# Multi-head attention over convolved projections, then normalised gated units

A Trainium2 kernel in raw Bass, and a series of changes to it. Each change is traced through the code, then its result is given.

The token attention part uses five engine queues; the tensor, scalar and vector queues run `B + 1` iterations of `STEPS` = 24 steps. The tensor engine computes scores for the row maxima (`scores`), transposed scores (`scores_T`) and, two steps later, the products with the values (`apply`). The scalar engine exponentiates the transposed scores into `probs`, a ring of `RING` slots; the vector engine reduces the maxima, the gpsimd engine helps to split q and k into parts, and the sync queue moves most of the replicated parts. Semaphores such as `st_full`, `p_ready`, `pv_done` and `pv_copied` order the queues, each counting one kind of event across all batches. The result goes through `hall` into the normalised gated units, which reuse four PSUM slots.

## The inputs

The reference program's inputs, by name, type and shape:

~~~text
x: float32 [8, 750, 128]
L0_tok_WQ: float32 [3, 128, 128]
L0_tok_WK: float32 [3, 128, 128]
L0_tok_WV: float32 [3, 128, 128]
L0_tok_BQ: float32 [128]
L0_tok_BK: float32 [128]
L0_tok_BV: float32 [128]
L0_attn_expand: float32 [128, 544]
L0_attn_project: float32 [256, 128]
L0_attn_position_bias_mult: float32 []
L0_ffn_router_w: float32 [64, 128]
L0_ffn_w1: float32 [512, 128]
L0_ffn_b1: float32 [512]
L0_ffn_w2: float32 [128, 512]
L0_ffn_b2: float32 [128]
~~~

## The kernel

This version passes the check below. Parts that the changes do not touch are left out, as marked.

~~~python
from contextlib import ExitStack
import concourse.bass as bass
from concourse import mybir
F32 = mybir.dt.float32
BF16 = mybir.dt.bfloat16
U32 = mybir.dt.uint32
ALU = mybir.AluOpType
ACT = mybir.ActivationFunctionType
AX = mybir.AxisListType
P = 128
B, LX = 8, 750
TAPS = 3
L = LX - TAPS + 1
NT = -(-L // P)
LP = NT * P
REST = L - (NT - 1) * P
HALF = L // 2
NH, DH = 8, 16
GH = 4
NG = NH // GH
KS = 6 * DH
KM = KS + 2
STEPS = NG * 2 * NT
LAG = 9
RING = 12
CONVS = 6
AHEAD = 6
TERMS = 6
QUARTERS = 2 * NG
QT = NT // 2
QL = QT * P
QW = (QL, L - QL)
Q_PART = (0, 0, 0, 1, 1, 2)
K_PART = (0, 1, 2, 0, 1, 0)
def rows(t):
    return P if t < NT - 1 else REST
def plain_wait(eng, sem, value):
    eng.wait_ge(sem, value)
def token_attention(nc, ctx, hall, ahead, x, wq, wk, wv, bq, bk, bv):
    def sb(name, shape, dt):
        return ctx.enter_context(nc.sbuf_tensor(name, shape, dt))
    def psum(name, shape, dt):
        return ctx.enter_context(nc.psum_tensor(name, shape, dt))
    def sem(name):
        return ctx.enter_context(nc.semaphore(name))
    w_sb = {n: sb("w_" + n, [P, TAPS, P], F32) for n in "qkv"}
    b_col = {n: sb("b_" + n, [P, 1], F32) for n in "qk"}
    bv_row = sb("bv_row", [P, P], F32)
    ident = sb("ident", [P, P], F32)
    ident_bf = sb("ident_bf", [P, P], BF16)
    warm = sb("warm", [P, 1], F32)
    warm_in = sb("warm_in", [P, 512], BF16)
    xT = sb("xT", [P, 2, LX + 2], F32)
    qk_z = sb("qk_z", [P, 2, L], F32)
    qk_e = sb("qk_e", [P, 2, L], F32)
    parts = {n: sb("parts_" + n, [P, 3, LP], BF16) for n in "qk"}
    q_rep = sb("q_rep", [KM, 2, 2, NH, QL], BF16)
    k_rep = sb("k_rep", [KM, 2, NH, LP], BF16)
    v_z = sb("v_z", [P, NT * P], F32)
    v_e = sb("v_e", [P, NT * P], F32)
    v_hat = sb("v_hat", [P, 2, NT * NH, 32], F32)
    probs = sb("probs", [P, RING, QL], F32)
    out_T = sb("out_T", [P, NG, LP], F32)
    inv_sum = sb("inv_sum", [P, 2, 4 * GH], F32)
# ... lines 65 to 82 left out
    p_res = sem("p_res")
    p_mid = sem("p_mid")
    p_split = sem("p_split")
    conv_full = sem("a_conv_full")
    z_copied = sem("a_z_copied")
# ... lines 88 to 105 left out
    p_ready = sem("c_p_ready")
    pv_done = sem("c_pv_done")
    pv_copied = sem("c_pv_copied")
    o_turned = sem("c_o_turned")
# ... lines 110 to 112 left out
    PADDED = 6
    def passed(n, which):
        return 4 * n - 2 + ("q", "k", "v0", "v1").index(which) + 1
    def bank_of(n, i):
        if n == 0:
            return ps_max[:, i // 2, i % 2, :] if i < 4 else (ps_st[:, 0, :], ps_pv)[i - 4]
        return ps_st[:, 1, :] if (n, i) == (1, 1) else ps_misc
    REP = TERMS * 16
    def replicate_q(eng, n, u, t):
        eng.dma_start(q_rep[DH * t:DH * (t + 1), n % 2, u, :, :],
                      parts["q"][:, Q_PART[t], QL * u:QL * (u + 1)]).then_inc(q_rep_done[u], 16)
    def replicate_k(eng, n, g, t):
        eng.dma_start(k_rep[DH * t:DH * (t + 1), n % 2, GH * g:GH * (g + 1), :],
                      parts["k"][GH * DH * g:GH * DH * (g + 1), K_PART[t], :]).then_inc(k_rep_done[g], 16)
    def probs_step(it, s):
        cb, cs = (it, s - LAG) if s >= LAG else (it - 1, s + STEPS - LAG)
        return (cb, cs) if 0 <= cb < B else None
    def turns(it):
        return (13, 14, 16, 17) if it < B else (1, 2, LAG + 2, LAG + 3)
    def pair_slot(n):
        return (ps_max[:, 0, :, :], ps_max[:, 1, :, :], ps_st[:, :, :])[n // 2 % 3]
    @block.sync
    def _(sp):
        def load_x(n):
            sp.dma_start(xT[:, n % 2, 0:LX], x[n, :, :]).then_inc(x_loaded[n % 2], 16)
        def load_w(n, w):
            sp.dma_start(w_sb[n][:, :, :], w).then_inc(loaded[n], 16)
# ... lines 140 to 148 left out
        for t, j in sorted(enumerate(Q_PART), key=lambda tj: tj[1]):
            sp.wait_ge((p_hi, p_mid, p_split)[j], 2)
            replicate_q(sp, 0, 0, t)
        for t in range(TERMS):
            replicate_q(sp, 0, 1, t)
        sp.wait_ge(p_split, 4)
        for t in range(TERMS):
            replicate_k(sp, 0, 1, t)
        def replicate_all_q(n):
            sp.wait_ge(qk_split, 2 * (n - 1) + 1)
            for u in range(2):
                if n > 1:
                    sp.wait_ge(p_ready, (n - 2) * 96 + 72 + 24 * u)
                for t in range(TERMS):
                    replicate_q(sp, n, u, t)
        def replicate_all_k(n):
            sp.wait_ge(qk_split, 2 * (n - 1) + 2)
            for g in range(NG):
                for t in range(TERMS):
                    replicate_k(sp, n, g, t)
        def maxima_rows(mb, k):
            g, u = k // 2, k % 2
            sp.wait_ge(mx_copied, mb * QUARTERS + k + 1)
            sp.dma_start(q_rep[KS:KM, mb % 2, u, GH * g:GH * g + GH, :], max_T[:, :]).then_inc(mx_rows, 16)
        for it in range(B):
            n = it + 1
            if it > 0:
                maxima_rows(it - 1, 3)
            maxima_rows(it, 0)
            if n < B:
                replicate_all_q(n)
            maxima_rows(it, 1)
            if n + 1 < B:
                sp.wait_ge(conv_full, CONVS * it + CONVS)
                load_x(n + 1)
            if n < B:
                replicate_all_k(n)
            maxima_rows(it, 2)
            if it == B - 1:
                ahead["load"](sp)
        maxima_rows(B - 1, 3)
    @block.gpsimd
    def _(pool):
        pool.memset(ident[:, :], 0.0).then_inc(ident_steps, 1)
        pool.wait_ge(ident_steps, 1)
        pool.affine_select(out=ident[:, :], in_=ident[:, :], compare_op=ALU.not_equal, fill=1.0, base=0,
                           pattern=[[-1, P]], channel_multiplier=1).then_inc(ident_steps, 1)
        pool.wait_ge(ident_steps, 2)
        pool.tensor_copy(ident_bf[:, :], ident[:, :]).then_inc(ident_set, 1)
        pool.wait_ge(ident_set, 1)
        pool.memset(k_rep[KS:KM, :, :, :], 1.0).then_inc(ones_set, 1)
        pool.wait_ge(ones_set, 1)
        ahead["start_scales"](pool)
        def negative(n, which):
            t = {"q": qk_e[:, 0, :], "k": qk_e[:, 1, :], "v0": v_e[:, 0:4 * P], "v1": v_e[:, 4 * P:NT * P]}[which]
            pool.wait_ge(z_exped, passed(n, which))
            pool.tensor_scalar(t, t, 1.0, -1.0, ALU.min, ALU.add).then_inc(z_negd, 1)
        def residue(n, w):
            i = "qk".index(w)
            pool.wait_ge(part_1, 2 * (n - 1) + i + 1)
            pool.tensor_tensor(qk_e[:, i, :], qk_z[:, i, :], parts[w][:, 0, 0:L], ALU.subtract).then_inc(qk_resid, 1)
        def third_part(n, w):
            i = "qk".index(w)
            pool.wait_ge(part_2, 2 * (n - 1) + i + 1)
            pool.tensor_tensor(parts[w][:, 2, 0:L], qk_e[:, i, :], parts[w][:, 1, 0:L], ALU.subtract).then_inc(qk_split, 1)
        negative(0, "v0")
        negative(0, "v1")
        for it in range(B):
            n = it + 1
            if n < B:
                for w in "qk":
                    negative(n, w)
                    residue(n, w)
                    third_part(n, w)
                negative(n, "v0")
                negative(n, "v1")
            if it == B - 1:
                ahead["constants"](pool)
            if it > 0:
                ahead["scales"](pool, it - 1, plain_wait)
        ahead["second_norm"](pool, 0, plain_wait)
        ahead["residual"](pool, 0)
    @block.scalar
    def _(act):
        act.wait_ge(ident_set, 1)
        act.activation(warm[:, :], ident[:, 0:1], ACT.Exp)
        def first_exp(i):
            w, cols = i // 2, slice(HALF * (i % 2), HALF * (i % 2) + HALF)
            if i % 2 == 0:
                act.wait_ge(loaded["qk"[w]], 32)
            act.wait_ge(conv_full, i + 1)
            act.activation(qk_e[:, w, cols], bank_of(0, i)[:, 0:HALF], ACT.Exp, bias=b_col["qk"[w]][:, 0:1]).then_inc(p_exp, 1)
        def first_high(i):
            w, cols = i // 2, slice(HALF * (i % 2), HALF * (i % 2) + HALF)
            act.wait_ge(z_copied, i + 1)
            act.copy(parts["qk"[w]][:, 0, cols], qk_z[:, w, cols]).then_inc(p_hi, 1)
        def first_middle(i):
            w, cols = i // 2, slice(HALF * (i % 2), HALF * (i % 2) + HALF)
            act.wait_ge(p_res, i + 1)
            act.copy(parts["qk"[w]][:, 1, cols], qk_e[:, w, cols]).then_inc(p_mid, 1)
        def exp_qk(n, w):
            i = "qk".index(w)
            act.wait_ge(z_copied, CONVS * n + 2 * i + 2)
            if n > 1:
                act.wait_ge(qk_split, 2 * (n - 2) + i + 1)
            else:
                act.wait_ge(p_split, 2 * i + 2)
            act.activation(qk_e[:, i, :], qk_z[:, i, :], ACT.Exp).then_inc(z_exped, 1)
        def exp_v(n, r):
            t = slice(4 * r * P, (4, NT)[r] * P)
            act.wait_ge(z_copied, CONVS * n + 5 + r)
            if n > 0:
                act.wait_ge(v_ready, 2 * (n - 1) + r + 1)
            act.activation(v_e[:, t], v_z[:, t], ACT.Exp).then_inc(z_exped, 1)
        def high_part(n, w):
            i = "qk".index(w)
            act.wait_ge(qk_elu, 2 * (n - 1) + i + 1)
            for done in (q_rep_done if w == "q" else k_rep_done):
                act.wait_ge(done, REP * n)
            act.copy(parts[w][:, 0, 0:L], qk_z[:, i, :]).then_inc(part_1, 1)
        def middle_part(n, w):
            i = "qk".index(w)
            act.wait_ge(qk_resid, 2 * (n - 1) + i + 1)
            act.copy(parts[w][:, 1, 0:L], qk_e[:, i, :]).then_inc(part_2, 1)
        def maxima_turned(mb, k):
            m = mb * QUARTERS + k
            act.wait_ge(mx_turned, m + 1)
            if m > 0:
                act.wait_ge(mx_rows, 16 * m)
            act.copy(max_T[:, :], ps_misc[0:2 * GH * QT, 0:P // 2].bitcast(BF16)).then_inc(mx_copied, 1)
        def copy_output(cb, i):
            act.wait_ge(pv_done, cb * STEPS + NT * i + NT)
            u = i % 2
            act.copy(out_T[:, i // 2, QL * u:QL * u + QW[u]], ps_pv[:, 0:QW[u]]).then_inc(pv_copied, 1)
        def between(it, s):
# ... lines 284 to 288 left out
            for cb in (it - 1, it):
                i = (s + (it - cb) * STEPS - LAG - 2 - (NT - 1)) / NT
                if 0 <= cb < B and i in range(4):
                    copy_output(cb, int(i))
# ... lines 293 to 305 left out
                    exp_qk(n, "q")
                if s == 4:
                    high_part(n, "q")
                if s == 6:
                    exp_qk(n, "k")
                if s == 10:
                    high_part(n, "k")
                if s == 11:
                    middle_part(n, "k")
        first_exp(0)
        first_high(0)
        for i in range(1, 4):
            first_exp(i)
            first_middle(i - 1)
            first_high(i)
        first_middle(3)
        act.wait_ge(padded, PADDED)
        for t, j in sorted(enumerate(K_PART), key=lambda tj: tj[1]):
            act.wait_ge((p_hi, p_mid, p_split)[j], 4)
            replicate_k(act, 0, 0, t)
        exp_v(0, 0)
        exp_v(0, 1)
        for it in range(B + 1):
            for s in range(STEPS):
                c = probs_step(it, s)
                for j in range(GH):
                    if c and (it < B or j % 2 == 0):
                        cb, cs = c
                        n, kt, w = GH * cs + j, cs % NT, QW[cs // NT % 2]
                        act.wait_ge(st_full, cb * 96 + n + (2 if it == B else 1))
                        if j == 0 and (cb > 0 or cs >= 3):
                            act.wait_ge(pv_done, cb * STEPS + cs - 2)
                        if it == B:
                            act.activation(probs[0:rows(kt), n % RING:n % RING + 2, 0:w], pair_slot(n)[0:rows(kt), :, 0:w],
                                           ACT.Exp, scale=DH ** -0.5).then_inc(p_ready, 2)
                        else:
                            act.activation(probs[0:rows(kt), n % RING, 0:w], ps_st[0:rows(kt), n % 2, 0:w], ACT.Exp,
                                           scale=DH ** -0.5).then_inc(p_ready, 1)
                    if j == 1:
                        between(it, s)
                after(it, s)
    @block.vector
    def _(dve):
        dve.memset(warm_in[:, :], 0.0625).then_inc(warm_set, 1)
        for n in "qk":
            dve.memset(parts[n][:, :, L:LP], 0.0).then_inc(padded, 1)
        dve.memset(out_T[:, :, L:LP], 1.0).then_inc(padded, 1)
        dve.memset(neg_max[:, :], 0.0).then_inc(padded, 1)
        dve.memset(max_parts[:, :], 0.0).then_inc(padded, 1)
        dve.memset(v_hat[:, :, :, DH:32], 0.0).then_inc(padded, 1)
        dve.wait_ge(padded, PADDED)
        dve.memset(v_hat[:, :, :, DH:DH + 1], 1.0).then_inc(v_padded, 1)
        def first_elu(i):
            w, cols = i // 2, slice(HALF * (i % 2), HALF * (i % 2) + HALF)
            dve.wait_ge(p_exp, i + 1)
            dve.tensor_scalar(qk_e[:, w, cols], qk_e[:, w, cols], 1.0, -1.0, ALU.min, ALU.add).then_inc(p_neg, 1)
            dve.wait_ge(p_neg, i + 1)
            dve.scalar_tensor_tensor(qk_z[:, w, cols], bank_of(0, i)[:, 0:HALF], b_col["qk"[w]][:, 0:1], qk_e[:, w, cols],
                                     ALU.add, ALU.max).then_inc(z_copied, 1)
        def first_residue(i):
            w, cols = i // 2, slice(HALF * (i % 2), HALF * (i % 2) + HALF)
            dve.wait_ge(p_hi, i + 1)
            dve.tensor_tensor(qk_e[:, w, cols], qk_z[:, w, cols], parts["qk"[w]][:, 0, cols], ALU.subtract).then_inc(p_res, 1)
        def first_third(i):
            w, cols = i // 2, slice(HALF * (i % 2), HALF * (i % 2) + HALF)
            dve.wait_ge(p_mid, i + 1)
            dve.tensor_tensor(parts["qk"[w]][:, 2, cols], qk_e[:, w, cols], parts["qk"[w]][:, 1, cols], ALU.subtract).then_inc(p_split, 1)
        def copy_qk(n, i):
            w, cols = i // 2, slice(HALF * (i % 2), HALF * (i % 2) + HALF)
            dve.wait_ge(conv_full, CONVS * n + i + 1)
            if i % 2 == 0 and n > 1:
                dve.wait_ge(qk_resid, 2 * (n - 2) + w + 1)
            dve.tensor_scalar(qk_z[:, w, cols], bank_of(n, i)[:, 0:HALF], b_col["qk"[w]][:, 0:1], None, ALU.add).then_inc(z_copied, 1)
        def copy_v(n, r):
            t, nt = slice(4 * r * P, (4, NT)[r] * P), (4, 2)[r]
            if n == 0 and r == 0:
                dve.wait_ge(loaded["v"], 32)
            dve.wait_ge(conv_full, CONVS * n + 5 + r)
            dve.tensor_tensor(v_z[:, t].rearrange("p (n d) -> p n d", d=P),
                              bank_of(n, 4 + r)[:, 0:nt * P].rearrange("p (n d) -> p n d", d=P),
                              bv_row[:, :].unsqueeze(1).broadcast_to([P, nt, P]), ALU.add).then_inc(z_copied, 1)
        def elu_qk(n, w):
            i = "qk".index(w)
            dve.wait_ge(z_negd, passed(n, w))
            dve.tensor_tensor(qk_z[:, i, :], qk_z[:, i, :], qk_e[:, i, :], ALU.max).then_inc(qk_elu, 1)
        def elu_v(n, r):
            t, nt = slice(4 * r * P, (4, NT)[r] * P), (4, 2)[r]
            dve.wait_ge(z_negd, passed(n, f"v{r}"))
            if n > 1:
                dve.wait_ge(pv_done, (n - 1) * STEPS)
            dve.tensor_tensor(v_hat[:, n % 2, 4 * r * NH:(4 * r + nt) * NH, 0:DH],
                              v_z[:, t].rearrange("p (n d) -> p n d", d=DH),
                              v_e[:, t].rearrange("p (n d) -> p n d", d=DH), ALU.max).then_inc(v_ready, 1)
        def outputs(cb, g, r):
            nt, k = (4, 2)[r], cb * 4 + 2 * g + r + 1
            dve.wait_ge(o_turned, k)
            o = ps_misc[:, 0:nt * P].rearrange("p (n d) -> p n d", d=32)
# ... lines 403 to 409 left out
        def maxima(mb, k):
# ... lines 411 to 415 left out
            dve.wait_ge(mx_hi, m + 1)
            dve.tensor_tensor(max_parts[:, w:2 * w], neg_max[:, w * k:w * k + w], max_parts[:, 0:w], ALU.subtract).then_inc(mx_split, 1)
        def row_max(it, n):
            g, t, j = n // 24, n % 24 // GH, n % GH
            col = ((2 * g + t // QT) * GH + j) * QT + t % QT
            dve.wait_ge(sc_full, it * 48 + n + 1)
            dve.tensor_reduce(neg_max[0:rows(t), col:col + 1], ps_max[0:rows(t), n % 2, :, 0:HALF],
                              AX.XY, ALU.max, negate=True).then_inc(sc_max, 1)
        def before(it, s):
# ... lines 425 to 432 left out
            if s == 21 and n + 1 < B:
                copy_qk(n + 1, 0)
            if s == 0 and it > 0:
                maxima(it - 1, 3)
            if s in (6, 12, 18) and it < B:
                maxima(it, s // 6 - 1)
            if it == B and s == 2:
                ahead["repeat_weights"](dve)
                ahead["normalise"](dve, 0)
                ahead["bias_sigmoid"](dve)
            if it > 0 and s - 1 in turns(it):
                k = turns(it).index(s - 1)
                outputs(it - 1, k // 2, k % 2)
        def between(it, s):
            n = it + 1
            if n < B:
                if s == 3:
                    elu_qk(n, "q")
                if s == 9:
                    elu_qk(n, "k")
                if s in (18, 23):
                    elu_v(n, (s - 18) // 5)
            if 0 < it < B and s in (19, 20, 21, 22):
                if s == 19:
                    dve.wait_ge(o_done, it * 4)
                ahead["statistics"](dve, it - 1, plain_wait, s - 19)
        first_elu(0)
        first_residue(0)
        for i in range(1, 4):
            first_elu(i)
            first_third(i - 1)
            first_residue(i)
        first_third(3)
        copy_v(0, 0)
        copy_v(0, 1)
        copy_qk(1, 0)
        elu_v(0, 0)
        elu_v(0, 1)
        for it in range(B + 1):
            for s in range(STEPS):
                before(it, s)
                if it < B:
                    row_max(it, 2 * s)
                between(it, s)
                if it < B:
                    row_max(it, 2 * s + 1)
    @block.tensor
    def _(pe):
        held = []
        def take(reader, value):
            if held:
                pe.wait_ge(*held.pop())
            held.append((reader, value))
            return ps_misc
        def scores_T(it, cb, cs, j):
            g, qh, kt = cs // 12, cs % 12 // NT, cs % NT
            n, h = GH * cs + j, GH * g + j
            out = ps_st[:, n % 2, :]
            if it == B:
                out = pair_slot(n)[:, j % 2, :]
                if j % 2 == 0 and n < GH * (STEPS - LAG) + 4:
                    pe.wait_ge(sc_max, it * 48)
                elif j % 2 == 0:
                    pe.wait_ge(p_ready, cb * 96 + n - 4)
            elif cb > 0 or n >= 2:
                pe.wait_ge(p_ready, cb * 96 + n - 1)
            else:
                pe.wait_ge(z_copied, CONVS - 1 + 3 * n)
            if cb == 0 and n == 0:
                pe.wait_ge(ones_set, 1)
                pe.wait_ge(v_padded, 1)
            if kt == 0 and j == 0:
                pe.wait_ge(mx_rows, 16 * (cb * QUARTERS + cs // NT + 1))
            pe.matmul(out[0:rows(kt), 0:QW[qh]], k_rep[0:KM, cb % 2, h, kt * P:kt * P + rows(kt)],
                      q_rep[0:KM, cb % 2, qh, h, 0:QW[qh]], start=True, stop=True).then_inc(st_full, 1)
        def scores(it, n):
            g, t, j = n // 24, n % 24 // GH, n % GH
            h = GH * g + j
            if n >= 2 or it > 0:
                pe.wait_ge(sc_max, it * 48 + n - 1)
            else:
# ... lines 514 to 518 left out
            for hh in range(2):
                last = pe.matmul(ps_max[0:rows(t), n % 2, hh, 0:HALF], q_rep[0:KS, it % 2, t // QT, h, t % QT * P:t % QT * P + rows(t)],
                                 k_rep[0:KS, it % 2, h, hh * HALF:hh * HALF + HALF], start=True, stop=True)
            last.then_inc(sc_full, 1)
        def apply(cb, cs):
            g, kt, w = cs // 12, cs % NT, QW[cs // NT % 2]
            pe.wait_ge(p_ready, cb * 96 + GH * cs + GH)
            if cs == 0:
                pe.wait_ge(v_ready, cb * 2 + 2)
            if kt == 0 and (cb > 0 or cs > 0):
                pe.wait_ge(pv_copied, cb * 4 + cs // NT)
            elif kt == 0:
                pe.wait_ge(z_copied, CONVS)
            for j in range(GH):
                n = GH * cs + j
                last = pe.matmul(ps_pv[32 * j:32 * j + 32, 0:w], v_hat[0:rows(kt), cb % 2, kt * NH + GH * g + j, :],
                                 probs[0:rows(kt), n % RING, 0:w], start=(kt == 0), stop=(kt == NT - 1), tile_position=(0, 32 * j))
            last.then_inc(pv_done, 1)
        def conv_tap(n, i, tap):
            if tap == 0 and n > 0 and (n, i) != (1, 1):
# ... lines 539 to 541 left out
            if tap == 0 and n == 0 and i % 2 == 0:
                pe.wait_ge(loaded["qk"[i // 2]], 32)
            lo = tap + HALF * (i % 2)
            ins = pe.matmul(bank_of(n, i)[:, 0:HALF], w_sb["qk"[i // 2]][:, tap, :], xT[:, n % 2, lo:lo + HALF],
                            start=(tap == 0), stop=(tap == TAPS - 1))
            if tap == TAPS - 1:
# ... lines 548 to 560 left out
        def turn_outputs(cb, g, r):
            nt = (4, 2)[r]
            bank = take(o_done, cb * 4 + 2 * g + r + 1)
            pe.wait_ge(pv_copied, cb * 4 + 2 * g + 2)
            for t in range(nt):
                last = pe.transpose(bank[:, t * P:(t + 1) * P], out_T[:, g, (4 * r + t) * P:(4 * r + t + 1) * P], ident[:, :])
            last.then_inc(o_turned, 1)
        def turn_maxima(mb, k):
            m = mb * QUARTERS + k
            bank = take(mx_copied, m + 1)
            pe.wait_ge(mx_split, m + 1)
            pe.transpose(bank[:, 0:P // 2].bitcast(BF16), max_parts[:, :], ident_bf[:, :]).then_inc(mx_turned, 1)
        def chunk(it, s):
            n = it + 1
            if n < B:
                if s < 6:
                    conv_tap(n, 2 + s // 3, s % 3)
                elif s < 12:
                    conv_v(n, s - 6)
            if n + 1 < B and s >= STEPS - AHEAD:
                conv_tap(n + 1, (s - 18) // 3, s % 3)
            if it > 0 and s in turns(it):
                k = turns(it).index(s)
                turn_outputs(it - 1, k // 2, k % 2)
        pe.wait_ge(warm_set, 1)
        for _ in range(9):
            pe.matmul(ps_pv[:, :], warm_in[:, 0:P], warm_in[:, :], start=True, stop=True)
        for i in range(4):
            for tap in range(TAPS):
                conv_tap(0, i, tap)
        for t in range(NT):
            conv_v(0, t)
        for i in range(2):
            for tap in range(TAPS):
                conv_tap(1, i, tap)
        pe.wait_ge(ident_set, 1)
        pe.wait_ge(padded, PADDED)
        for it in range(B + 1):
            for s in range(STEPS):
                c = probs_step(it, s)
                if it < B:
                    scores(it, 2 * s)
                if c:
                    scores_T(it, *c, 0)
                    scores_T(it, *c, 1)
                p = s - LAG - 2
                cb, cs = (it, p) if p >= 0 else (it - 1, p + STEPS)
                if 0 <= cb < B:
                    apply(cb, cs)
                if s == 0 and it > 0:
                    turn_maxima(it - 1, 3)
                if s in (6, 12, 18) and it < B:
                    turn_maxima(it, s // 6 - 1)
                if it < B:
                    scores(it, 2 * s + 1)
                if c:
                    scores_T(it, *c, 2)
                    scores_T(it, *c, 3)
                chunk(it, s)
QK = 16
E2 = 256
NE, CAP = 64, 128
FFN = 512
NF = FFN // P
EPS = 1e-5
NEG = -1e30
PLACES = ([("values", 0), ("values", 1), ("local", 0), ("local", 1)] + [("scores", t) for t in range(NT)]
          + [("turn3", 0), ("logits", 0), ("turn_max", 0)]
          + [("ffn1", f) for f in range(NF)] + [("ranks", 0), ("scores_T", 0), ("scores_T", 1), ("scores_T", 2), ("ffn2", 0),
             ("scores_T", 3), ("scores_T", 4), ("scores_T", 5), ("ffn2", 1), ("turn2", 0), ("attend", 0), ("qk", 0),
             ("turn_att", 0), ("qk", 1), ("project", 0)])
SLOT = {place: n % 4 for n, place in enumerate(PLACES)}
def gated_ahead(nc, ctx, hall, expand, project, pos_mult, router_T, w1_T, b1, w2_T, b2):
    def sb(name, shape, dt):
        return ctx.enter_context(nc.sbuf_tensor(name, shape, dt))
    def sem(name):
        return ctx.enter_context(nc.semaphore(name))
    expand_sb = sb("expand_sb", [P, 2 * QK + 2 * E2], F32)
# ... lines 639 to 669 left out
    N_MADE = 26
    S = {n: sem("g_" + n) for n in ("x_stat", "x_agg", "x_pool", "x_nx1", "x_nx2", "x_hn", "x_turned")}
    def scale(n, which, t=None):
        return rs_all[:, bass.ds((n * 3 + which) * NT + (t or 0), NT if t is None else 1)]
    def load(sp):
        for dst, src in ((expand_sb[:, :], expand), (project_sb[:, :, :], project.rearrange("(a p) n -> p a n", a=2)),
                         (router_sb[:, :], router_T), (w1_sb[:, :], w1_T), (w2_sb[:, :, :], w2_T.rearrange("(f p) n -> p f n", f=NF)),
                         (b1_col[:, :], b1), (b2_row[:, :], bass.AP(tensor=b2.tensor, offset=0, ap=[[0, P], [1, P]])),
                         (mult_col[:, :], bass.AP(tensor=pos_mult.tensor, offset=0, ap=[[0, P], [1, 1]]))):
            sp.dma_start(dst, src).then_inc(loaded, 16)
    def constants(pool):
        count = [0]
        def step(ins):
            count[0] += 1
            ins.then_inc(made, 1)
            pool.wait_ge(made, count[0])
        def select(t, op, fill, base, per_partition, per_column):
            step(pool.affine_select(out=t, in_=t, compare_op=op, fill=fill, base=base,
                                    pattern=[[per_column, t.shape[-1]]], channel_multiplier=per_partition))
# ... lines 689 to 712 left out
    def bias_exp(act, k):
        if k == 0:
            act.wait_ge(made, N_MADE)
        else:
            act.wait_ge(biased, 3)
        act.activation(bias_fac[:, :], bias_fac[:, :], ACT.Exp).then_inc(biased, 1)
    def bias_sigmoid(dve):
        dve.wait_ge(biased, 1)
        dve.tensor_scalar(bias_fac[:, :], bias_fac[:, :], 1.0, None, ALU.add).then_inc(biased, 1)
        dve.wait_ge(biased, 2)
        dve.reciprocal(bias_fac[:, :], bias_fac[:, :]).then_inc(biased, 1)
    def repeat_weights(dve):
        dve.wait_ge(loaded, 16 * 8)
        for j in range(2):
            dve.tensor_copy(qk_w[:, j, :, :], expand_sb[:, QK * j:QK * j + QK].unsqueeze(1).broadcast_to([P, 6, QK])).then_inc(by_term, 1)
# ... lines 728 to 736 left out
    def start_scales(pool):
        pool.memset(half_neg[:, :], -0.5).then_inc(S["x_pool"], 8)
    def scales(pool, n, wait_apart):
        def step(k, ins):
            ins.then_inc(S["x_pool"], 1)
            wait_apart(pool, S["x_pool"], n * 8 + k + 9)
# ... lines 743 to 752 left out
    def second_norm(pool, n, wait_apart):
        wait_apart(pool, S["x_nx1"], n + 1)
        if not isinstance(n, int) or n > 0:
            wait_apart(pool, S["x_turned"], n)
        pool.tensor_tensor(nx2[:, :, :], nx1[:, :, :], scale(n, 2).unsqueeze(2).broadcast_to([P, NT, P]),
                           ALU.mult).then_inc(S["x_nx2"], 1)
    def normalise(dve, n):
        dve.wait_ge(S["x_pool"], n * 8 + 12)
        if not isinstance(n, int) or n > 0:
            dve.wait_ge(S["x_hn"], n)
        for t in range(NT):
            last = dve.tensor_scalar(nx1[:, t, :], hall[:, bass.ds(n * LP + t * P, P)], scale(n, 0, t),
                                     scale(n, 1, t), ALU.mult, ALU.add)
        last.then_inc(S["x_nx1"], 1)
    def residual(pool, n):
        pool.tensor_tensor(hn[:, :, :], nx1[:, :, :], hall[:, bass.ds(n * LP, LP)].rearrange("p (t c) -> p t c", c=P),
                           ALU.add).then_inc(S["x_hn"], 1)
# ... lines 770 to 779 left out
def gated_units(nc, ctx, G, hall, out):
    def sb(name, shape, dt):
        return ctx.enter_context(nc.sbuf_tensor(name, shape, dt))
    def sem(name):
        return ctx.enter_context(nc.semaphore(name))
# ... lines 785 to 804 left out
    vals = sb("vals", [P, NT, P + 1], F32)
    gel_l = sb("gel_l", [P, HALF], F32)
    localT = sb("localT", [P, LP], F32)
    nmax = sb("nmax", [P, NT], F32)
# ... lines 809 to 841 left out
    slots = ctx.enter_context(nc.psum_tensor("slots", [P, 4, 1024], F32))
    setup = sem("g_setup")
    N_SETUP = 8
    S = {n: sem("g_" + n) for n in (
# ... lines 846 to 861 left out
    def wait_apart(eng, sem, value):
        if not isinstance(value, int):
            value = eng.to_reg(value)
            eng.wait_ge(loaded, 16 * 8)
        eng.wait_ge(sem, value)
    def first(it, at):
        return isinstance(it, int) and it <= at
# ... lines 869 to 885 left out
    def _(pool):
        count = [0]
        def step(ins):
            count[0] += 1
            ins.then_inc(setup, 1)
            pool.wait_ge(setup, count[0])
# ... lines 892 to 900 left out
        def chain(sem, per, n, k, ins):
            ins.then_inc(sem, 1)
            wait_apart(pool, sem, n * per + k + 1)
        def body(it, stages):
# ... lines 905 to 916 left out
            if z:
# ... lines 918 to 921 left out
                pool.tensor_tensor(lg_d[:, :, 0:NE], lg[:, :, :], top[:, :, 0:1].broadcast_to([P, NT, NE]),
                                   ALU.subtract).then_inc(S["z_d"], 1)
                pool.tensor_tensor(lg_d[:, :, NE:NE + 1], top[:, :, 1:2], top[:, :, 0:1], ALU.subtract).then_inc(S["z_d"], 1)
            if x and not first(it, -1):
                G["second_norm"](pool, it + 1, wait_apart)
# ... lines 927 to 961 left out
    def _(act):
        act.wait_ge(loaded, 16 * 8)
        def body(it, stages):
            x, y, z = stages
            def local(j):
                act.wait_ge(S["x_loc"], it * 2 + j + 1)
                if j or not first(it, 0):
                    act.wait_ge(S["x_localT"], it * 2 + j)
                act.activation(gel_l[:, :], slots[:, SLOT["local", j], 512:512 + HALF], ACT.Gelu).then_inc(S["x_gel_l"], 1)
            def logits(n):
                act.wait_ge(S["z_d"], n * 2 + 2)
                if not first(it, 1):
                    act.wait_ge(S["z_p2"], n)
                act.activation(lg_e[:, :, :], lg_d[:, :, :], ACT.Exp).then_inc(S["z_e"], 1)
            if y:
                for j, (t0, nt) in enumerate(((0, 4), (4, 2))):
                    act.wait_ge(S["x_val"], it * 2 + j + 1)
                    if j or not first(it, 0):
                        act.wait_ge(S["x_vals"], it * 2 + j)
                    act.activation(gel[:, 0:nt, :], slots[:, SLOT["values", j], 0:nt * E2].rearrange("p (t c) -> p t c", c=E2)[:, :, P:E2],
# ... lines 982 to 997 left out
            if z:
                for f in range(NF):
# ... lines 1000 to 1002 left out
                    act.activation(hid[:, f, 0:L].rearrange("p (a l) -> p a l", a=2),
                                   slots[:, SLOT["ffn1", f], :].rearrange("p (a l) -> p a l", a=2)[:, :, 0:HALF],
                                   ACT.Gelu, bias=b1_col[:, f:f + 1]).then_inc(S["z_hid"], 1)
            if z and not y:
# ... lines 1007 to 1019 left out
            def split(j, second):
# ... lines 1021 to 1028 left out
                act.copy(part_a[:, j, :].rearrange("p (a l) -> p a l", a=2),
                         slots[0:KS, SLOT["qk", j], :].rearrange("p (a l) -> p a l", a=2)[:, :, 0:HALF]).then_inc(S["x_part_a"], 1)
            if x:
                act.wait_ge(S["x_turned"], it + 2)
# ... lines 1033 to 1041 left out
        def maxima(it):
            act.wait_ge(S["y_turned_max"], it + 1)
            if not first(it, 0):
                act.wait_ge(S["y_rows"], it * 32)
            act.copy(nmax_T[:, :], slots[0:2 * NT, SLOT["turn_max", 0], 0:P // 2].bitcast(BF16)).then_inc(S["y_maxT"], 1)
        run(act, body)
    @block.vector
    def _(dve):
        def split_first(n, j):
            z_ps = slots[0:KS, SLOT["qk", j], :].rearrange("p (a l) -> p a l", a=2)[:, :, 0:HALF]
            dve.wait_ge(S["x_part_a"], n * 2 + j + 1)
            dve.scalar_tensor_tensor(left_a[:, j, :].rearrange("p (a l) -> p a l", a=2), part_a[:, j, :].rearrange("p (a l) -> p a l", a=2),
                                     take_out[:, j, 0:1], z_ps, ALU.mult, ALU.add).then_inc(S["x_left"], 1)
        def split_rest(n, j):
            dve.wait_ge(S["x_part_b"], n * 2 + j + 1)
            dve.scalar_tensor_tensor(qk_rep[0:KS, j, 0:L], part_b[:, j, :], take_out[:, j, 1:2], left_a[:, j, :],
                                     ALU.mult, ALU.add).then_inc(S["x_rep"], 1)
        def body(it, stages):
# ... lines 1060 to 1062 left out
            def maxima(t):
                dve.wait_ge(S["y_sc"], it * NT + t + 1)
                dve.tensor_reduce(nmax[0:rows(t), t:t + 1], slots[0:rows(t), SLOT["scores", t], 0:min(P * (t + 1), L)],
                                  AX.X, ALU.max, negate=True).then_inc(S["y_max"], 1)
            def values(j):
                t0, nt = ((0, 4), (4, 2))[j]
                dve.wait_ge(S["x_gel"], it * 2 + j + 1)
                dve.tensor_tensor(vals[:, t0:t0 + nt, 0:P], slots[:, SLOT["values", j], 0:nt * E2].rearrange("p (t c) -> p t c", c=E2)[:, :, 0:P],
                                  gel[:, 0:nt, :], ALU.mult).then_inc(S["x_vals"], 1)
            def transform(j):
                n, ts = it - 1, slice(3 * j, 3 * j + 3)
                dve.wait_ge(S["z_f2"], n * 2 + j + 1)
                if not first(it, 1):
                    dve.wait_ge(S["z_yg"], n)
                dve.tensor_tensor(y_b[:, ts, :], slots[:, SLOT["ffn2", j], 0:3 * P].rearrange("p (t c) -> p t c", c=P),
                                  b2_row[:, :].unsqueeze(1).broadcast_to([P, 3, P]), ALU.add).then_inc(S["z_yb"], 1)
            def local(j):
                dve.wait_ge(S["x_gel_l"], it * 2 + j + 1)
                dve.tensor_tensor(localT[:, HALF * j:HALF * j + HALF], slots[:, SLOT["local", j], 0:HALF], gel_l[:, :],
                                  ALU.mult).then_inc(S["x_localT"], 1)
            if z:
# ... lines 1084 to 1097 left out
            if y:
# ... lines 1099 to 1110 left out
                dve.wait_ge(S["y_hi"], it + 1)
                dve.tensor_tensor(nmax_parts[:, NT:2 * NT], nmax[:, :], nmax_parts[:, 0:NT], ALU.subtract).then_inc(S["y_split"], 1)
            if first(it, -1):
                G["statistics"](dve, B - 1, wait_apart)
# ... lines 1115 to 1188 left out
    def _(pe):
# ... lines 1190 to 1192 left out
        def body(it, stages):
# ... lines 1194 to 1196 left out
            if not first(it, 0):
                before = [("turn_att", 0, "y_attT", it), ("project", 0, "y_h2", it)]
                if x or y:
                    before += [("qk", j, "x_left", it * 2 + j + 1) for j in range(2)]
                for name, j, reader, value in before:
                    tenants[SLOT[name, j]] = (S[reader], value)
            def take(name, i, reader, value):
                k = SLOT[name, i]
                if k in tenants:
                    pe.wait_ge(*tenants[k])
                tenants[k] = (S[reader], value)
                return slots[:, k, :]
            def pieces(lo, hi):
                return [(a, min(b, hi)) for a, b in ((lo, 512), (512, 1024)) if a < min(b, hi)] if lo < 512 else [(lo, hi)]
            def turn(slot, src):
                for t in range(NT):
                    last = pe.transpose(slot[:, t * P:(t + 1) * P], src[:, t, :], ident[:, :])
                return last
            def ffn1(f):
                n = it - 1
                o = take("ffn1", f, "z_hid", n * NF + f + 1)
                for h in range(2):
                    last = pe.matmul(o[:, 512 * h:512 * h + HALF], w1_sb[:, f * P:(f + 1) * P], nx3T[:, h * HALF:(h + 1) * HALF],
                                     start=True, stop=True)
                last.then_inc(S["z_f1"], 1)
# ... lines 1222 to 1253 left out
            def local(j):
                o = take("local", j, "x_localT", it * 2 + j + 1)
                for a in range(2):
                    c = 2 * QK + a * E2
                    last = pe.matmul(o[:, 512 * a:512 * a + HALF], expand_sb[:, c:c + P], nx2T[:, j * HALF:(j + 1) * HALF],
                                     start=True, stop=True)
                last.then_inc(S["x_loc"], 1)
            def scores_T(k):
                o = take("scores_T", k, "y_raw", it * NT + k + 1)
                if k == 0:
                    pe.wait_ge(S["y_rows"], it * 32 + 32)
                w = L - P * k
                for a, b in pieces(0, w):
                    diag = a == 0
                    last = pe.matmul(o[0:rows(k), a:b], qk_rep[0:KM, 1, k * P:k * P + rows(k)], qk_rep[0:KM, 0, k * P + a:k * P + b],
                                     start=True, stop=not diag)
                    if diag:
                        last = pe.matmul(o[0:rows(k), 0:rows(k)], ident_bf[0:rows(k), 0:rows(k)], mask_k[0:rows(k), 0:rows(k)],
                                         start=False, stop=True)
                last.then_inc(S["y_st"], 1)
            def qk(j):
                n = it + 1
                o = take("qk", j, "x_left", n * 2 + j + 1)
# ... lines 1277 to 1361 left out
def build(nc, x, wq, wk, wv, bq, bk, bv, expand, project, pos_mult, router_T, w1_T, b1, w2_T, b2, out):
    with ExitStack() as whole:
        hall = whole.enter_context(nc.sbuf_tensor("hall", [P, B * LP], F32))
        ahead = gated_ahead(nc, whole, hall, expand, project, pos_mult, router_T, w1_T, b1, w2_T, b2)
        with ExitStack() as ctx:
            token_attention(nc, ctx, hall, ahead, x, wq, wk, wv, bq, bk, bv)
        with ExitStack() as ctx:
            gated_units(nc, ctx, ahead, hall, out)
def kernel(**inputs):
# ... lines 1371 to 1373 left out
    def plain(name):
        return np.ascontiguousarray(inputs[name])
# ... lines 1376 to 1393 left out
    args = [nc.dram_tensor(n, a.shape, mybir.dt.from_np(a.dtype), kind="ExternalInput").ap() for n, a in arrays.items()]
    args.append(nc.dram_tensor("out_h", (B, L, P), F32, kind="ExternalOutput").ap())
# ... lines 1396 to 1398 left out
~~~

## The check

Each version is built for the chip and then run in the instruction-level simulator with its race detector on. The run must end, and the outputs must be finite and agree with the reference within bounds. A version can fail by a data race (a PSUM bank conflict among them), a semaphore race, a deadlock, NaN or inf, wrong values, a read of memory that it has not written, or a refusal by the build. The simulator fills memory that was never written with NaN and refuses most reads of bytes that still belong to an earlier tile.

## Change 1, to the kernel above

~~~diff
--- before.py
+++ after.py
@@ -333,8 +333,8 @@
                         cb, cs = c
                         n, kt, w = GH * cs + j, cs % NT, QW[cs // NT % 2]
                         act.wait_ge(st_full, cb * 96 + n + (2 if it == B else 1))
-                        if j == 0 and (cb > 0 or cs >= 3):
-                            act.wait_ge(pv_done, cb * STEPS + cs - 2)
+                        if j == 0 and (cb > 0 or cs >= 4):
+                            act.wait_ge(pv_done, cb * STEPS + cs - 3)
                         if it == B:
                             act.activation(probs[0:rows(kt), n % RING:n % RING + 2, 0:w], pair_slot(n)[0:rows(kt), :, 0:w],
                                            ACT.Exp, scale=DH ** -0.5).then_inc(p_ready, 2)
~~~

The `pv_done` wait in front of each step's first `probs` exponential is lowered by one step, and it now begins at `cs >= 4` instead of `cs >= 3`. Two things are to be checked: whether every `apply` that reads a `probs` slot has finished before `ACT.Exp` rewrites that slot with `RING = 12`, and whether the `st_full` wait orders that write behind `apply(cb, cs - 3)` on the tensor queue.

Each step writes four of the 12 slots, so step `cs` rewrites the slots that `apply(cb, cs - 3)` reads. Each `apply` raises `pv_done` once, so the lowered count shows only that `apply(cb, cs - 4)` has finished, and at `cs == 3` in batch 0 there is no such wait. This semaphore alone leaves the last reader open.

Every exponential also stands behind the `st_full` wait, whose count a `scores_T` of the same step raises. In iteration `s` the tensor queue issues `scores_T` of step `s - LAG` and `apply` of step `s - LAG - 2`, so `apply(cb, cs - 3)` is issued one iteration before step `cs`. At the batch seam the distance is the same, `s` = 8 against 9. The Trainium skill's page "TensorE: Matmul & The Clock Gate" states that matmuls start and complete in program order. The `st_full` count therefore proves that all four matmuls of that `apply` have read `probs`.

Verdict: it passes the check.

Result: the version passed the check.

## Change 2, on top of change 1

~~~diff
--- before.py
+++ after.py
@@ -22,7 +22,7 @@
 KM = KS + 2
 STEPS = NG * 2 * NT
 LAG = 9
-RING = 12
+RING = 16
 CONVS = 6
 AHEAD = 6
 TERMS = 6
@@ -196,6 +196,13 @@
         pool.wait_ge(ident_steps, 2)
         pool.tensor_copy(ident_bf[:, :], ident[:, :]).then_inc(ident_set, 1)
         pool.wait_ge(ident_set, 1)
+        def first_third(i):
+            w, cols = i // 2, slice(HALF * (i % 2), HALF * (i % 2) + HALF)
+            pool.wait_ge(p_mid, i + 1)
+            pool.tensor_tensor(parts["qk"[w]][:, 2, cols], qk_e[:, w, cols], parts["qk"[w]][:, 1, cols], ALU.subtract).then_inc(p_split, 1)
+        for i in range(4):
+            first_third(i)
+        pool.wait_ge(p_split, 4)
         pool.memset(k_rep[KS:KM, :, :, :], 1.0).then_inc(ones_set, 1)
         pool.wait_ge(ones_set, 1)
         ahead["start_scales"](pool)
@@ -366,10 +373,6 @@
             w, cols = i // 2, slice(HALF * (i % 2), HALF * (i % 2) + HALF)
             dve.wait_ge(p_hi, i + 1)
             dve.tensor_tensor(qk_e[:, w, cols], qk_z[:, w, cols], parts["qk"[w]][:, 0, cols], ALU.subtract).then_inc(p_res, 1)
-        def first_third(i):
-            w, cols = i // 2, slice(HALF * (i % 2), HALF * (i % 2) + HALF)
-            dve.wait_ge(p_mid, i + 1)
-            dve.tensor_tensor(parts["qk"[w]][:, 2, cols], qk_e[:, w, cols], parts["qk"[w]][:, 1, cols], ALU.subtract).then_inc(p_split, 1)
         def copy_qk(n, i):
             w, cols = i // 2, slice(HALF * (i % 2), HALF * (i % 2) + HALF)
             dve.wait_ge(conv_full, CONVS * n + i + 1)
@@ -460,9 +463,7 @@
         first_residue(0)
         for i in range(1, 4):
             first_elu(i)
-            first_third(i - 1)
             first_residue(i)
-        first_third(3)
         copy_v(0, 0)
         copy_v(0, 1)
         copy_qk(1, 0)
@@ -605,7 +606,8 @@
                     scores_T(it, *c, 1)
                 p = s - LAG - 2
                 cb, cs = (it, p) if p >= 0 else (it - 1, p + STEPS)
-                if 0 <= cb < B:
+                if 0 <= cb < B and cs % 2 == 1:
+                    apply(cb, cs - 1)
                     apply(cb, cs)
                 if s == 0 and it > 0:
                     turn_maxima(it - 1, 3)
~~~

`RING` grows to 16, the four `first_third` subtractions move from the vector queue to the gpsimd queue ahead of the `k_rep` memset, and `apply` is issued in pairs. Two things are to be checked: whether `pv_done` at `cs - 3` covers the last reader of each `probs` slot, and whether the `p_mid`, `p_split` and `ones_set` waits order the moved subtractions without a circular wait.

With 16 slots and four per step, step `cs` rewrites the slots that `apply(cb, cs - 4)` reads. That `apply` brings `pv_done` to `cb * STEPS + cs - 3`, and the first reuse is at `cs == 4`, where the wait begins. Its pair is issued no later than the iteration of step `cs - 1` and needs exponentials only up to step `cs - 3`; the `scores_T` calls ahead of it need none after step `cs - 2`, and a `kt == 0` `apply` needs a `copy_output` two iterations back. The last reader is covered and the wait ends.

`first_middle` waits for `p_res`, which follows the write of `qk_e`, and raises `p_mid` after writing part 1, so `pool.wait_ge(p_mid, i + 1)` orders both operands. The chain behind `p_mid` uses `conv_full`, `p_exp`, `p_neg`, `z_copied`, `p_hi` and `p_res`; none of it waits for `p_split` or `ones_set`, and `ident_set` is raised before the calls. Four `p_split` increments meet the waits of 2 and 4. `pool.wait_ge(p_split, 4)` lets every Q7 core finish before the memset, and `scores_T` waits for `ones_set` only after the batch 0 convolutions that feed the chain.

Verdict: it passes the check.

Result: the version passed the check.

## Change 3, on top of change 2

~~~diff
--- before.py
+++ after.py
@@ -340,8 +340,8 @@
                         cb, cs = c
                         n, kt, w = GH * cs + j, cs % NT, QW[cs // NT % 2]
                         act.wait_ge(st_full, cb * 96 + n + (2 if it == B else 1))
-                        if j == 0 and (cb > 0 or cs >= 4):
-                            act.wait_ge(pv_done, cb * STEPS + cs - 3)
+                        if j == 0 and (cb > 0 or cs >= 3):
+                            act.wait_ge(pv_done, cb * STEPS + cs - 2)
                         if it == B:
                             act.activation(probs[0:rows(kt), n % RING:n % RING + 2, 0:w], pair_slot(n)[0:rows(kt), :, 0:w],
                                            ACT.Exp, scale=DH ** -0.5).then_inc(p_ready, 2)
~~~

The `pv_done` wait before each step's first `probs` exponential is raised by one step, to `cs - 2`, and begins at `cs >= 3`. Two things are to be checked: whether the tensor queue can reach `apply(cb, cs - 3)` in its paired order without needing a `p_ready` count from the waiting step, and whether the raised count covers every reader of the `probs` slots being rewritten with `RING = 16`.

The raised count is the increment of `apply(cb, cs - 3)`. For even `cs` that step is odd, and its pair is issued one iteration earlier. For odd `cs` it opens the pair issued in the iteration of step `cs` itself, behind `scores_T` for `j` 0 and 1. The `st_full` wait already requires the first of these. The second needs no exponential after step `cs - 1`, the `apply` needs those of step `cs - 3`, and one with `kt == 0` needs a `copy_output` two iterations back on the scalar queue. None needs an exponential of step `cs`, so no circle closes.

Four slots per step and `RING = 16` give step `cs` the slots of step `cs - 4`. `pv_done` rises once per `apply`, in step order, so the count includes `apply(cb, cs - 4)`. At `cs == 3` in batch 0, slots 12 to 15 are still unused. At a batch seam step 0 takes over from step 20, and the count reaches step 21. Every reader has finished before the write.

Verdict: it passes the check.

Result: the version passed the check.

## Change 4, on top of change 2

~~~diff
--- before.py
+++ after.py
@@ -606,8 +606,7 @@
                     scores_T(it, *c, 1)
                 p = s - LAG - 2
                 cb, cs = (it, p) if p >= 0 else (it - 1, p + STEPS)
-                if 0 <= cb < B and cs % 2 == 1:
-                    apply(cb, cs - 1)
+                if 0 <= cb < B:
                     apply(cb, cs)
                 if s == 0 and it > 0:
                     turn_maxima(it - 1, 3)
~~~

The tensor engine goes back to issuing one `apply` per step instead of a pair at every odd step. Two things are to be checked: whether each `apply` finds its `p_ready` and `pv_copied` counts at its new place in the queue without a circular wait, and whether `pv_done` at `cs - 3` covers the last reader of each `probs` slot with `RING = 16`.

Each `apply` waits for the four `p_ready` counts of its own step, and it is issued in the iteration in which the scalar queue works two steps further on. Step 6 has `kt == 0`, is issued in iteration 17 and waits for `pv_copied` at `cb * 4 + 1`. `copy_output(cb, 0)` raises that count; the scalar queue issues it in iteration 16, behind `pv_done` at `cb * STEPS` + 6. The `apply` of step 5 raises this in tensor iteration 16, behind two `scores_T` of step 7 that need exponentials only through step 6. Steps 12, 18 and the next batch's 0 have the same spacing, so no circle forms.

With `RING = 16` and four slots per step, step `cs` rewrites the slots of step `cs - 4`. Their reader is `apply(cb, cs - 4)`, whose increment brings `pv_done` to exactly `cb * STEPS + cs - 3`. It is issued two iterations before `scores_T` of step `cs`, so the wait ends, and it covers the last reader.

Verdict: it passes the check.

Result: the version passed the check.
